# A change to a kernel

A Trainium2 kernel in raw Bass for eight cores. Each change is traced through the code before it is run; then its result is given, and at the end why.

## The inputs

The reference program's inputs, by name, type and shape, before any split over the cores:

~~~text
L0_attn_x: float32 [8, 2048, 1024]
L0_attn_Wq: float32 [1024, 1024]
L0_attn_Wk: float32 [1024, 1024]
L0_attn_Wv: float32 [1024, 1024]
L0_attn_Wo: float32 [1024, 1024]
L0_ffn_Ws1: float32 [1024, 4096]
L0_ffn_bs1: float32 [4096]
L0_ffn_Ws2: float32 [2048, 1024]
L0_ffn_bs2: float32 [1024]
L0_ffn_We1: float32 [12, 1024, 6144]
L0_ffn_be1: float32 [12, 6144]
L0_ffn_We2: float32 [12, 3072, 1024]
L0_ffn_be2: float32 [12, 1024]
L0_ffn_Wr: float32 [1024, 12]
L0_ffn_br: float32 [12]
~~~

## The kernel

This version passes the check below. Parts that the changes do not touch are left out, as marked.

~~~python
import numpy as np
import ml_dtypes
import concourse.bass as bass
import concourse.mybir as mybir
from concourse.bass_utils import run_bass_kernel_spmd
F32 = mybir.dt.float32
BF16 = mybir.dt.bfloat16
I32 = mybir.dt.int32
ALU = mybir.AluOpType
AF = mybir.ActivationFunctionType
AX = mybir.AxisListType
T = 2048
D = 1024
NT = T // 128
NF = D // 128
NQ = 4
QT = 512
E = 12
HS = 2048
HR = 3072
NSC = HS // 128
NRC = HR // 128
TAU = 1.5
EPS_LN = 1e-5
EPS_AT = 1e-12
B = 256
NB = (2 * T + E * (B - 1)) // B
NCH = NRC + NRC // 2
FAR = 1.0e6
PLACE = [28, 29, 30, 24, 25, 26, 27] + list(range(8, 24)) + list(range(8)) + list(range(31, 36))
CF_EPS = 0
CF_EAT = 1
CF_PID = 2
CF_DESC = 3
CF_THR = CF_DESC + E
NTHR = T // B - 1
CF_LT = CF_THR + NTHR
CF_IOE = CF_LT + E * E
CF_BLK = CF_IOE + E
CF_BR = CF_BLK + NB
CF_BS1 = CF_BR + E
NCF = CF_BS1 + 2 * NSC
def build_program():
    nc = bass.Bass("TRN2", target_bir_lowering=False)
    x_in = nc.dram_tensor("x", [T, D], F32, kind="ExternalInput").ap()
    wat = nc.dram_tensor("wat", [4, 128, NF * D], F32, kind="ExternalInput").ap()
    ws1 = nc.dram_tensor("ws1", [NSC, 128, 2048], F32, kind="ExternalInput").ap()
    ws2 = nc.dram_tensor("ws2", [NSC // 2, 128, 2048], F32, kind="ExternalInput").ap()
    we = nc.dram_tensor("we", [E * NCH * 128, 2048], F32, kind="ExternalInput").ap()
    be1 = nc.dram_tensor("be1", [E * 128, 2 * NRC], F32, kind="ExternalInput").ap()
    be2 = nc.dram_tensor("be2", [E, D], F32, kind="ExternalInput").ap()
    wr = nc.dram_tensor("wr", [128, NF * E], F32, kind="ExternalInput").ap()
    cf_in = nc.dram_tensor("cf", [128, NCF], F32, kind="ExternalInput").ap()
    bs2_in = nc.dram_tensor("bs2", [128, D], F32, kind="ExternalInput").ap()
    cb_in = nc.dram_tensor("cb", [128, 7 * 128], BF16, kind="ExternalInput").ap()
    out = nc.dram_tensor("out", [T, D], F32, kind="ExternalOutput").ap()
    x1d = nc.dram_tensor("x1d", [T, D], F32, kind="Internal").ap()
    xn2d = nc.dram_tensor("xn2d", [T, D], BF16, kind="Internal").ap()
    yshd = nc.dram_tensor("yshd", [T, D], F32, kind="Internal").ap()
    xg = nc.dram_tensor("xg", [NB * B, D], BF16, kind="Internal").ap()
    yg = nc.dram_tensor("yg", [NB * B, D], F32, kind="Internal").ap()
    stack = []
    def enter(cm):
        h = cm.__enter__()
        stack.append(cm)
        return h
    def sb(name, cols, dtype):
        return enter(nc.sbuf_tensor("t_" + name, [128, cols], dtype))
    def release(mark):
        while len(stack) > mark:
            stack.pop().__exit__(None, None, None)
    def sem(name):
        return enter(nc.semaphore(name))
    bank = [enter(nc.psum_tensor(f"b{i}", [128, 512], F32)) for i in range(8)]
    bank16 = [b.ap().bitcast(BF16) for b in bank]
    s_const = sem("s_const")
    s_ones = sem("s_ones")
    s_zero = sem("s_zero")
    s_xgz = sem("s_xgz")
    s_wr = sem("s_wr")
    s_wat = [sem(f"s_wat{i}") for i in range(4)]
    s_x = [sem(f"s_xi{i}") for i in range(2)]
    s_lst = sem("s_lst")
    s_lag = sem("s_lag")
    s_lsd = sem("s_lsd")
    s_lrs = sem("s_lrs")
    s_xn = sem("s_xn")
    s_ttr = sem("s_ttr")
    s_tev = sem("s_tev")
    s_pj = sem("s_pj")
    s_exp = sem("s_exp")
    s_min = sem("s_min")
    s_elu = sem("s_elu")
    s_pv = sem("s_pv")
    s_vev = sem("s_vev")
    s_sc = sem("s_sc")
    s_scev = sem("s_scev")
    s_nd = sem("s_nd")
    s_rc = sem("s_rc")
    s_dv = sem("s_dv")
    s_sb = sem("s_sb")
    s_po = sem("s_po")
    s_yev = sem("s_yev")
    s_t = sem("s_t")
    s_x1 = sem("s_x1")
    s_xn2 = sem("s_xn2")
    s_x1st = sem("s_x1st")
    s_xn2st = sem("s_xn2st")
    s_rl = sem("s_rl")
    s_lg = sem("s_lg")
    s_rt = sem("s_rt")
    s_sig = sem("s_sig")
    s_pos = sem("s_pos")
    s_xs = [sem(f"s_xs{i}") for i in range(2)]
    s_scat = [sem(f"s_scat{i}") for i in range(2)]
    s_ws1 = sem("s_ws1")
    s_ws2 = sem("s_ws2")
    s_sup = sem("s_sup")
    s_sgel = sem("s_sgel")
    s_sact = sem("s_sact")
    s_sdn = sem("s_sdn")
    s_ysh = sem("s_ysh")
    s_yshst = [sem(f"s_yshst{i}") for i in range(2)]
    s_wc = [sem(f"s_wc{i}") for i in range(NCH)]
    s_bi = [sem(f"s_bi{i}") for i in range(2)]
    s_b2 = [sem(f"s_b2_{i}") for i in range(2)]
    s_xb = [sem(f"s_xb{i}") for i in range(2)]
    s_xtr = sem("s_xtr")
    s_xT = sem("s_xT")
    s_up = sem("s_up")
    s_gel = sem("s_gel")
    s_act = sem("s_act")
    s_dn = sem("s_dn")
    s_ye = sem("s_ye")
    s_yst = sem("s_yst")
    s_g = [sem(f"s_g{i}") for i in range(2)]
    s_ld = [sem(f"s_ld{i}") for i in range(2)]
    s_fa = sem("s_fa")
    s_fb = sem("s_fb")
    s_fst = sem("s_fst")
    s_fag = sem("s_fag")
    s_fsd = sem("s_fsd")
    s_frs = sem("s_frs")
    s_fn = sem("s_fn")
    s_fo = sem("s_fo")
    s_out = [sem(f"s_out{i}") for i in range(2)]
    cf = sb("cf", NCF, F32)
    bs2 = sb("bs2c", D, F32)
    cb = sb("cb", 7 * 128, BF16)
    wrb = sb("wrb", NF * E, BF16)
    lg = sb("lg", NT * E, F32)
    slot1 = sb("slot1", NT, I32)
    slot2 = sb("slot2", NT, I32)
    w1 = sb("w1", NT, F32)
    w2 = sb("w2", NT, F32)
    idxw = sb("idxw", NB, I32)
    idxb = sb("idxb", NB, I32)
    idxe = sb("idxe", NB, I32)
    st = sb("st", 48, F32)
    mv = sb("mv", 8, F32)
    sd = sb("sd", 4, F32)
    rs = sb("rs", 4, F32)
    bi = [sb(f"bi{i}", 2 * NRC, F32) for i in range(2)]
    xb0 = sb("xb0", 2 * D, BF16)
    xT0 = sb("xT0", NF * B, BF16)
    idb, ones, upper, mask4 = cb[:, 0:128], cb[:, 128:256], cb[:, 256:384], cb[:, 384:896]
    top = len(stack)
    xn2T = sb("xn2T", NF * T, BF16)
    low = len(stack)
    watt = sb("watt", 4 * NF * D, BF16)
    xq = [sb(f"xq{i}", 4 * D, F32) for i in range(2)]
    xnb = sb("xnb", 4 * D, BF16)
    xn2b = sb("xn2b", 4 * D, BF16)
    xnT = sb("xnT", NF * QT, BF16)
    qk = sb("qk", 2 * NF * QT, BF16)
    vA = sb("vA", 4 * 16 * 65, BF16)
    ktok = sb("ktok", D, BF16)
    scT = sb("scT", 4 * 512, BF16)
    att = sb("att", D, BF16)
    Sf = sb("Sf", 8 * 65, F32)
    Sb = sb("Sb", 8 * 65, BF16)
    eb = sb("eb", 2 * 512, BF16)
    rcp = sb("rcp", 16, F32)
    ysb = qk.ap().bitcast(F32)
    attnT = xnT
    release(low)
    ws1b = sb("ws1b", NSC * 2048, BF16)
    xs = [sb(f"xs{i}", 4 * D, BF16) for i in range(2)]
    sb("hole", 3 * 2048, BF16)
    ws2b = sb("ws2b", NSC * D, BF16)
    sact = sb("sact", NSC * 512, BF16)
    sga = sb("sga", 2 * 512, F32)
    ysh = sb("ysh", 2 * D, F32)
    ra = sb("ra", NT * E, F32)
    rb = sb("rb", NT * E, F32)
    oh1 = sb("oh1", NT * E, F32)
    oh2 = sb("oh2", NT * E, F32)
    mb = sb("mb", NT * E, BF16)
    rm = sb("rm", 4 * NT, F32)
    rn = sb("rn", NB * E, F32)
    ro = sb("ro", 4 * E, F32)
    rp = sb("rp", 4 * NB, F32)
    release(top)
    wexp = sb("wexp", NCH * 2048, BF16)
    xb = [xb0, sb("xb1", 2 * D, BF16)]
    xT = [xT0, sb("xT1", NF * B, BF16)]
    act = sb("act", NRC * B, BF16)
    ga = sb("ga", 3 * B, F32)
    yb = sb("yb", 2 * D, F32)
    b2 = [sb(f"b2_{i}", D, F32) for i in range(2)]
    release(top)
    g1 = [sb(f"g1_{i}", D, F32) for i in range(2)]
    g2 = [sb(f"g2_{i}", D, F32) for i in range(2)]
    fy = [sb(f"fy{i}", D, F32) for i in range(2)]
    fx = [sb(f"fx{i}", D, F32) for i in range(2)]
    def head(g, h):
        return 4 * (g // 2) + h, g % 2
    def head_rows(hh):
        return slice(64 * hh, 64 * hh + 64)
    def tensor_program(t):
        t.wait_ge(s_const, 48)
        def transpose8(bk, src, count):
            for j in range(8):
                i = t.transpose(bank16[bk][:, j * 128:(j + 1) * 128], src(j), idb)
            i.then_inc(count, 1)
        for q in range(NQ):
            for i in range(4):
                k = 16 * q + i
                t.wait_ge(s_xn, 4 * q + i + 1)
                if k >= 2:
                    t.wait_ge(s_tev, k - 1)
                transpose8(2 + k % 2, lambda j: xnb[:, i * D + j * 128:i * D + (j + 1) * 128], s_ttr)
            t.wait_ge(s_tev, 16 * q + 4)
            for u in range(16):
                m, f = u // 8, u % 8
                if f == 0:
                    t.wait_ge(s_wat[m], 64)
                if u >= 2:
                    t.wait_ge(s_elu, 16 * q + u - 1)
                elif q > 0:
                    t.wait_ge(s_yev, 8 * q - 1 + u)
                for j in range(NF):
                    c0 = m * 8192 + j * D + f * 128
                    i = t.matmul(bank[u % 2][:, :], watt[:, c0:c0 + 128], xnT[:, j * QT:(j + 1) * QT],
                                 start=(j == 0), stop=(j == NF - 1))
                i.then_inc(s_pj, 1)
            t.wait_ge(s_wat[2], 64)
            for g in range(8):
                i4, h = g // 2, g % 2
                if g >= 2:
                    t.wait_ge(s_vev, 8 * q + g - 1)
                else:
                    t.wait_ge(s_elu, 16 * q + 15 + g)
                for j in range(NF):
# ... lines 255 to 315 left out
            for g in range(8):
                i4, h = g // 2, g % 2
                if g >= 2:
                    t.wait_ge(s_yev, 8 * q + g - 1)
                else:
                    t.wait_ge(s_vev, 8 * q + 7 + g)
                for j in range(NF):
# ... lines 323 to 341 left out
        def prefix_counts():
            t.wait_ge(s_rt, 14)
            t.matmul(bank[6][:, 0:NT * E], upper, mb[:, :], start=True, stop=False)
            for j in range(NT - 1):
                m = NT - 1 - j
                t.matmul(bank[6][:, (j + 1) * E:NT * E].rearrange("p (a b) -> p a b", a=m), ones,
                         mb[:, j * E:(j + 1) * E].unsqueeze(1).to_broadcast([128, m, E]),
                         start=False, stop=(j == NT - 2))
            for j in range(NT):
                i = t.matmul(bank[7][:, 0:E], ones, mb[:, j * E:(j + 1) * E], start=(j == 0), stop=(j == NT - 1))
            i.then_inc(s_pos, 1)
        for q in range(NQ):
            for sc in range(NSC):
                u = NSC * q + sc
                if q == 0:
                    t.wait_ge(s_ws1, 16 * NSC)
                if u >= 2:
                    t.wait_ge(s_sact, u - 1)
                for ag in range(2):
                    for j in range(NF):
                        c0 = sc * 2048 + ag * 1024 + j * 128
                        i = t.matmul(bank[2 * (u % 2) + ag][:, :], ws1b[:, c0:c0 + 128],
                                     xn2T[:, j * T + q * QT:j * T + (q + 1) * QT],
                                     start=(j == 0), stop=(j == NF - 1))
                i.then_inc(s_sup, 1)
                if u == 3:
                    prefix_counts()
            t.wait_ge(s_sact, NSC * (q + 1))
            t.wait_ge(s_ws2, 16 * NSC // 2)
            for g in range(8):
                i4, h = g // 2, g % 2
                if 8 * q + g >= 2:
                    t.wait_ge(s_ysh, 8 * q + g - 1)
                for sc in range(NSC):
                    i = t.matmul(bank[4 + g % 2][:, :], sact[:, sc * 512 + i4 * 128:sc * 512 + (i4 + 1) * 128],
                                 ws2b[:, sc * D + h * 512:sc * D + h * 512 + 512],
                                 start=(sc == 0), stop=(sc == NSC - 1))
                i.then_inc(s_sdn, 1)
        def gather_T(s, tt):
            k = 2 * s + tt
            if tt == 0:
                t.wait_ge(s_xb[s % 2], 16 * (s // 2 + 1))
            if k > 0:
                t.wait_ge(s_xT, k)
            transpose8(3, lambda j: xb[s % 2][:, tt * D + j * 128:tt * D + (j + 1) * 128], s_xtr)
        gather_T(0, 0)
        gather_T(0, 1)
        for s in range(NB):
# ... lines 390 to 406 left out
            if s > 0:
                t.wait_ge(s_ye, 4 * s)
            else:
                t.wait_ge(s_ysh, 8 * NQ)
            for sc in range(NRC):
                if sc % 2 == 0:
# ... lines 413 to 421 left out
    def scalar_program(a):
        a.wait_ge(s_const, 48)
        eps = cf[:, CF_EPS:CF_EPS + 1]
        def tev(k, dst):
            a.wait_ge(s_ttr, k + 1)
            a.activation(dst, bank16[2 + k % 2].rearrange("p (j c) -> p j c", j=8), AF.Copy).then_inc(s_tev, 1)
        def ln_sqrt(k):
            a.wait_ge(s_lag, k + 1)
            a.activation(sd[:, :], mv.ap().rearrange("p (i two) -> p i two", two=2)[:, :, 1], AF.Sqrt,
                         bias=eps).then_inc(s_lsd, 1)
        xnT_v = xnT.ap().rearrange("p (j c) -> p j c", j=8)
        xn2T_v = xn2T.ap().rearrange("p (j c) -> p j c", j=8)
        for q in range(NQ):
            ln_sqrt(3 * q)
            for i in range(4):
# ... lines 437 to 446 left out
            for c in range(4):
# ... lines 448 to 450 left out
                a.activation(xnT_v[:, :, c * 128:(c + 1) * 128],
                             bank16[2 + (k + 1) % 2].rearrange("p (j c) -> p j c", j=8), AF.Identity,
                             bias=cf[:, CF_EAT:CF_EAT + 1]).then_inc(s_tev, 1)
            for g in range(8):
                i4, h = g // 2, g % 2
# ... lines 456 to 466 left out
        a.activation(w1[:, :], rm[:, 2 * NT:3 * NT], AF.Sigmoid, scale=1.0 / TAU).then_inc(s_sig, 1)
        for u in range(NQ * NSC):
            sc = u % NSC
            a.wait_ge(s_sup, u + 1)
            a.activation(sga[:, (u % 2) * 512:(u % 2) * 512 + 512], bank[2 * (u % 2) + 1][:, :], AF.Gelu,
                         bias=cf[:, CF_BS1 + NSC + sc:CF_BS1 + NSC + sc + 1]).then_inc(s_sgel, 1)
        def xT_ev(s, tt):
            k = 2 * s + tt
            a.wait_ge(s_xtr, k + 1)
            a.activation(xT[s % 2].ap().rearrange("p (j c) -> p j c", j=8)[:, :, tt * 128:(tt + 1) * 128],
                         bank16[3].rearrange("p (j c) -> p j c", j=8), AF.Copy).then_inc(s_xT, 1)
        xT_ev(0, 0)
        xT_ev(0, 1)
        a.wait_ge(s_sdn, 8 * NQ)
        a.wait_ge(s_yshst[0], 8 * NT)
        a.wait_ge(s_yshst[1], 8 * NT)
# ... lines 483 to 499 left out
    def vector_program(v):
        v.wait_ge(s_const, 48)
        v.memset(vA[:, :], 1.0).then_inc(s_ones, 1)
        def ln(k, src):
            for i in range(4):
                for h in range(2):
                    z = v.bn_stats(st[:, (2 * i + h) * 6:(2 * i + h) * 6 + 6], src(i)[:, h * 512:h * 512 + 512])
            z.then_inc(s_lst, 1)
            v.wait_ge(s_lst, k + 1)
            for i in range(4):
                z = v.bn_aggr(mv[:, 2 * i:2 * i + 2], st[:, 12 * i:12 * i + 12])
            z.then_inc(s_lag, 1)
            v.wait_ge(s_lsd, k + 1)
            v.reciprocal(rs[:, :], sd[:, :]).then_inc(s_lrs, 1)
            v.wait_ge(s_lrs, k + 1)
        def tile(buf, i):
            return buf[:, i * D:(i + 1) * D]
        for q in range(NQ):
            x = xq[q % 2]
            v.wait_ge(s_x[q % 2], 16 * (q // 2 + 1))
# ... lines 520 to 522 left out
            for i in range(4):
                v.tensor_scalar(tile(xnb, i), tile(x, i), mv[:, 2 * i:2 * i + 1], rs[:, i:i + 1], ALU.subtract,
                                ALU.mult).then_inc(s_xn, 1)
            for u in range(16):
                e2 = eb[:, (u % 2) * 512:(u % 2) * 512 + 512]
                v.wait_ge(s_exp, 16 * q + u + 1)
                v.tensor_scalar(e2, e2, 1.0, None, ALU.min, ALU.bypass).then_inc(s_min, 1)
                v.wait_ge(s_min, 16 * q + u + 1)
                v.scalar_tensor_tensor(qk[:, u * QT:(u + 1) * QT], bank[u % 2][:, :], 1.0, e2, ALU.add,
                                       ALU.max).then_inc(s_elu, 1)
            for c in range(4):
                n = 4 * q + c
                for g in range(4):
                    v.wait_ge(s_sc, 6 * n + g + 1)
                    v.tensor_tensor(scT[:, g * 512:(g + 1) * 512], bank[4 + g % 2][:, :], mask4,
                                    ALU.mult).then_inc(s_scev, 1)
                if n > 0:
                    v.wait_ge(s_tev, 16 * q + 4 + 2 * c if c > 0 else 16 * (q - 1) + 12)
                for g in range(4):
                    nd = bank[6 + g % 2][:, 0:260].rearrange("p (h e) -> p h e", h=4)
# ... lines 543 to 547 left out
                    v.tensor_tensor(att[:, g // 2 * 512:(g // 2 + 1) * 512].rearrange(
                        "p (h two e) -> p h two e", h=4, two=2)[:, :, g % 2, :], nd[:, :, 0:64],
                                    rcp[:, 4 * g:4 * g + 4].unsqueeze(2).to_broadcast([128, 4, 64]),
                                    ALU.mult).then_inc(s_dv, 1)
                if n < NT - 1:
                    for p in range(2):
                        v.wait_ge(s_sc, 6 * n + 5 + p)
                        sf = Sf[:, p * 260:(p + 1) * 260]
                        if n == 0:
                            v.tensor_copy(sf, bank[4 + p][:, 0:260]).then_inc(s_scev, 1)
                        else:
                            v.tensor_tensor(sf, sf, bank[4 + p][:, 0:260], ALU.add).then_inc(s_scev, 1)
                    for p in range(2):
                        v.wait_ge(s_scev, 6 * n + 5 + p)
# ... lines 562 to 564 left out
            for i in range(4):
                v.tensor_scalar(tile(ysb, i), tile(ysb, i), mv[:, 2 * i:2 * i + 1], rs[:, i:i + 1], ALU.subtract,
                                ALU.mult).then_inc(s_t, 1)
            for i in range(4):
                v.wait_ge(s_t, 4 * q + i + 1)
                v.tensor_tensor(tile(x, i), tile(x, i), tile(ysb, i), ALU.add).then_inc(s_x1, 1)
            v.wait_ge(s_x1, 4 * (q + 1))
            ln(3 * q + 2, lambda i: tile(x, i))
# ... lines 573 to 575 left out
            for i in range(4):
                v.tensor_scalar(tile(xn2b, i), tile(x, i), mv[:, 2 * i:2 * i + 1], rs[:, i:i + 1], ALU.subtract,
                                ALU.mult).then_inc(s_xn2, 1)
            for i in range(4):
                n = 4 * q + i
                v.wait_ge(s_rl, n + 1)
                v.tensor_tensor(lg[:, n * E:(n + 1) * E], bank[6 + n % 2][:, 0:E], cf[:, CF_BR:CF_BR + E],
                                ALU.add).then_inc(s_lg, 1)
        def by_tile(buf):
            return buf[:, 0:NT * E].rearrange("p (n e) -> p n e", n=NT)
        def per_tile(ap):
            return ap.unsqueeze(2).to_broadcast([128, NT, E])
        def per_expert(ap):
            return ap.unsqueeze(1).to_broadcast([128, NT, E])
        lg3, ra3, rb3, oh13, oh23 = by_tile(lg), by_tile(ra), by_tile(rb), by_tile(oh1), by_tile(oh2)
        desc = per_expert(cf[:, CF_DESC:CF_DESC + E])
        m1, m2, dd, rk = (rm[:, i * NT:(i + 1) * NT] for i in range(4))
        v.wait_ge(s_lg, NT)
        v.wait_ge(s_xn2st, 16 * NQ)
        v.wait_ge(s_x1st, 16 * NQ)
        v.wait_ge(s_tev, 16 * NQ)
        v.tensor_reduce(m1, lg3, AX.X, ALU.max).then_inc(s_rt, 1)
        v.wait_ge(s_rt, 1)
        v.tensor_tensor(ra3, lg3, per_tile(m1), ALU.is_equal).then_inc(s_rt, 1)
        v.wait_ge(s_rt, 2)
        v.tensor_tensor(rb3, ra3, desc, ALU.mult).then_inc(s_rt, 1)
        v.wait_ge(s_rt, 3)
        v.tensor_reduce(rk, rb3, AX.X, ALU.max).then_inc(s_rt, 1)
        v.wait_ge(s_rt, 4)
        v.tensor_tensor(oh13, rb3, per_tile(rk), ALU.is_equal).then_inc(s_rt, 1)
        v.wait_ge(s_rt, 5)
        v.scalar_tensor_tensor(ra[:, :], oh1[:, :], -1e30, lg[:, :], ALU.mult, ALU.add).then_inc(s_rt, 1)
        v.wait_ge(s_rt, 6)
        v.tensor_reduce(m2, ra3, AX.X, ALU.max).then_inc(s_rt, 1)
        v.wait_ge(s_rt, 7)
        v.tensor_tensor(rb3, ra3, per_tile(m2), ALU.is_equal).then_inc(s_rt, 1)
        v.wait_ge(s_rt, 8)
        v.tensor_tensor(ra3, rb3, desc, ALU.mult).then_inc(s_rt, 1)
        v.wait_ge(s_rt, 9)
        v.tensor_reduce(rk, ra3, AX.X, ALU.max).then_inc(s_rt, 1)
        v.wait_ge(s_rt, 10)
        v.tensor_tensor(oh23, ra3, per_tile(rk), ALU.is_equal).then_inc(s_rt, 1)
        v.tensor_tensor(dd, m1, m2, ALU.subtract).then_inc(s_rt, 1)
        v.wait_ge(s_rt, 12)
        v.tensor_tensor(mb[:, :], oh1[:, :], oh2[:, :], ALU.add).then_inc(s_rt, 1)
        v.wait_ge(s_sig, 1)
        v.tensor_scalar(w2[:, :], w1[:, :], -1.0, 1.0, ALU.mult, ALU.add).then_inc(s_rt, 1)
        cmp7 = rn[:, 0:E * NTHR].rearrange("p (e k) -> p e k", e=E)
        more, start = ro[:, 0:E], ro[:, E:2 * E]
        pre12 = rn[:, 0:E * E].rearrange("p (e k) -> p e k", e=E)
        cmpb = rn[:, 0:NB * E].rearrange("p (b e) -> p b e", b=NB)
        ebk, fw, same, again = (rp[:, i * NB:(i + 1) * NB] for i in range(4))
        def place_slots(part):
            if part == 0:
                v.wait_ge(s_pos, 1)
                v.tensor_tensor(cmp7, bank[7][:, 0:E].unsqueeze(2).to_broadcast([128, E, NTHR]),
                                cf[:, CF_THR:CF_THR + NTHR].unsqueeze(1).to_broadcast([128, E, NTHR]),
                                ALU.is_gt).then_inc(s_rt, 1)
                v.wait_ge(s_rt, 15)
                v.tensor_reduce(more, cmp7, AX.X, ALU.add).then_inc(s_rt, 1)
                v.wait_ge(s_rt, 16)
                v.tensor_tensor(pre12, more.unsqueeze(1).to_broadcast([128, E, E]),
                                cf[:, CF_LT:CF_LT + E * E].rearrange("p (e k) -> p e k", e=E), ALU.mult).then_inc(s_rt, 1)
                v.wait_ge(s_rt, 17)
                v.tensor_reduce(start, pre12, AX.X, ALU.add).then_inc(s_rt, 1)
            elif part == 1:
                v.wait_ge(s_rt, 18)
                v.tensor_tensor(start, start, cf[:, CF_IOE:CF_IOE + E], ALU.add).then_inc(s_rt, 1)
                v.wait_ge(s_rt, 19)
                v.scalar_tensor_tensor(ra3, per_expert(start), float(B),
                                       bank[6][:, 0:NT * E].rearrange("p (n e) -> p n e", n=NT), ALU.mult,
                                       ALU.add).then_inc(s_rt, 1)
                v.wait_ge(s_rt, 20)
                v.tensor_tensor(rb3, oh13, ra3, ALU.mult).then_inc(s_rt, 1)
                v.wait_ge(s_rt, 21)
                v.tensor_reduce(m1, rb3, AX.X, ALU.add).then_inc(s_rt, 1)
            elif part == 2:
                v.wait_ge(s_rt, 22)
                v.tensor_tensor(rb3, oh23, ra3, ALU.mult).then_inc(s_rt, 1)
                v.wait_ge(s_rt, 23)
                v.tensor_reduce(m2, rb3, AX.X, ALU.add).then_inc(s_rt, 1)
                v.wait_ge(s_rt, 24)
                v.tensor_copy(slot1[:, :], m1).then_inc(s_rt, 1)
                v.tensor_copy(slot2[:, :], m2).then_inc(s_rt, 1)
            elif part == 3:
                v.tensor_tensor(cmpb, cf[:, CF_BLK:CF_BLK + NB].unsqueeze(2).to_broadcast([128, NB, E]),
                                start.unsqueeze(1).to_broadcast([128, NB, E]), ALU.is_ge).then_inc(s_rt, 1)
                v.wait_ge(s_rt, 27)
                v.tensor_reduce(ebk, cmpb, AX.X, ALU.add).then_inc(s_rt, 1)
                v.wait_ge(s_rt, 28)
                v.tensor_scalar(idxe[:, :], ebk, -1.0, None, ALU.add, ALU.bypass).then_inc(s_rt, 1)
                v.tensor_scalar(fw, ebk, 128.0, -128.0, ALU.mult, ALU.add).then_inc(s_rt, 1)
            elif part == 4:
                v.wait_ge(s_rt, 30)
                v.tensor_scalar(idxb[:, :], fw, cf[:, CF_PID:CF_PID + 1], None, ALU.add, ALU.bypass).then_inc(s_rt, 1)
                v.tensor_scalar(same, ebk, float(NCH * 128), float(-NCH * 128), ALU.mult, ALU.add).then_inc(s_rt, 1)
                v.wait_ge(s_rt, 32)
                v.tensor_scalar(fw, same, cf[:, CF_PID:CF_PID + 1], None, ALU.add, ALU.bypass).then_inc(s_rt, 1)
                v.tensor_tensor(again[:, 1:NB], ebk[:, 1:NB], ebk[:, 0:NB - 1], ALU.is_equal).then_inc(s_rt, 1)
            elif part == 5:
                v.wait_ge(s_rt, 34)
                v.scalar_tensor_tensor(fw[:, 1:NB], again[:, 1:NB], FAR, fw[:, 1:NB], ALU.mult, ALU.add).then_inc(s_rt, 1)
                v.wait_ge(s_rt, 35)
                v.tensor_copy(idxw[:, :], fw).then_inc(s_rt, 1)
        for q in range(NQ):
            for sc in range(NSC):
                u = NSC * q + sc
                v.wait_ge(s_sgel, u + 1)
                v.scalar_tensor_tensor(sact[:, sc * 512:(sc + 1) * 512], bank[2 * (u % 2)][:, :],
                                       cf[:, CF_BS1 + sc:CF_BS1 + sc + 1], sga[:, (u % 2) * 512:(u % 2) * 512 + 512],
                                       ALU.add, ALU.mult).then_inc(s_sact, 1)
                if 4 <= u < 10:
                    place_slots(u - 4)
            for g in range(8):
                i4, h = g // 2, g % 2
                n = 4 * q + i4
                c0 = (n % 2) * D + h * 512
                v.wait_ge(s_sdn, 8 * q + g + 1)
                if n >= 2:
                    v.wait_ge(s_yshst[n % 2], 16 * (n // 2))
                v.tensor_tensor(ysh[:, c0:c0 + 512], bank[4 + g % 2][:, :], bs2[:, h * 512:h * 512 + 512],
                                ALU.add).then_inc(s_ysh, 1)
        v.wait_ge(s_yshst[0], 8 * NT)
        v.wait_ge(s_yshst[1], 8 * NT)
        for s in range(NB):
            for c in range(NRC):
                u = NRC * s + c
                v.wait_ge(s_gel, u + 1)
                v.scalar_tensor_tensor(act[:, c * B:(c + 1) * B], bank[u % 3][:, 0:B], bi[s % 2][:, c:c + 1],
                                       ga[:, (u % 3) * B:(u % 3 + 1) * B], ALU.add, ALU.mult).then_inc(s_act, 1)
            v.wait_ge(s_dn, 12 * (s + 1))
            v.wait_ge(s_b2[s % 2], 16 * (s // 2 + 1))
            if s > 0:
                v.wait_ge(s_yst, 16 * s)
            for tt in range(2):
                for h in range(2):
                    v.tensor_tensor(yb[:, tt * D + h * 512:tt * D + h * 512 + 512], bank[4 + 2 * tt + h][:, :],
                                    b2[s % 2][:, h * 512:h * 512 + 512], ALU.add).then_inc(s_ye, 1)
        for n in range(NT):
            i = n % 2
            y = fy[i][:, :]
            v.wait_ge(s_ld[i], 32 * (n // 2 + 1))
            v.wait_ge(s_g[i], 32 * (n // 2 + 1))
            v.scalar_tensor_tensor(y, g1[i][:, :], w1[:, n:n + 1], y, ALU.mult, ALU.add).then_inc(s_fa, 1)
            v.wait_ge(s_fa, n + 1)
            v.scalar_tensor_tensor(y, g2[i][:, :], w2[:, n:n + 1], y, ALU.mult, ALU.add).then_inc(s_fb, 1)
            v.wait_ge(s_fb, n + 1)
            v.bn_stats(st[:, 12 * i:12 * i + 6], fy[i][:, 0:512])
            v.bn_stats(st[:, 12 * i + 6:12 * i + 12], fy[i][:, 512:1024]).then_inc(s_fst, 1)
            v.wait_ge(s_fst, n + 1)
            v.bn_aggr(mv[:, 2 * i:2 * i + 2], st[:, 12 * i:12 * i + 12]).then_inc(s_fag, 1)
            v.wait_ge(s_fsd, n + 1)
            v.reciprocal(rs[:, i:i + 1], sd[:, i:i + 1]).then_inc(s_frs, 1)
            v.wait_ge(s_frs, n + 1)
            v.tensor_scalar(y, y, mv[:, 2 * i:2 * i + 1], rs[:, i:i + 1], ALU.subtract, ALU.mult).then_inc(s_fn, 1)
            v.wait_ge(s_fn, n + 1)
            v.tensor_tensor(y, y, fx[i][:, :], ALU.add).then_inc(s_fo, 1)
    def gpsimd_program(g):
        def cast(dst, src, count):
            g.dma_start(dst, src).then_inc(count, 16)
        for m in range(4):
            for k in range(4):
                cast(watt[:, m * 8192 + k * 2048:m * 8192 + (k + 1) * 2048], wat[m, :, k * 2048:(k + 1) * 2048], s_wat[m])
            if m == 0:
                cast(wrb[:, :], wr[:, :], s_wr)
        for sc in range(NSC):
            if sc == 0:
                g.wait_ge(s_pj, 16 * NQ - 8)
            elif sc == 4:
                g.wait_ge(s_pj, 16 * NQ)
            elif sc == 8:
                g.wait_ge(s_pv, 8 * NQ)
            elif sc == 12:
                g.wait_ge(s_po, 8 * NQ)
            cast(ws1b[:, sc * 2048:(sc + 1) * 2048], ws1[sc], s_ws1)
        g.wait_ge(s_x1st, 16 * NQ)
        g.wait_ge(s_xn2st, 16 * NQ)
        g.wait_ge(s_ttr, 16 * NQ)
        for k in range(NSC // 2):
            cast(ws2b[:, k * 2048:(k + 1) * 2048], ws2[k], s_ws2)
        g.wait_ge(s_rt, 36)
        g.wait_ge(s_xgz, 16 * NB)
        for q in range(NQ):
            g.wait_ge(s_xs[q % 2], 16 * (q // 2 + 1))
            for i in range(4):
                n = 4 * q + i
                for slot in (slot1, slot2):
                    g.indirect_dma_start(
                        out=xg, out_offset=bass.IndirectOffsetOnAxis(ap=slot[:, n:n + 1], axis=0),
                        in_=xs[q % 2][:, i * D:(i + 1) * D], in_offset=None).then_inc(s_scat[q % 2], 16)
        def bias_up(s):
            g.indirect_dma_start(out=bi[s % 2][:, :], out_offset=None, in_=be1,
                                 in_offset=bass.IndirectOffsetOnAxis(ap=idxb[:, s:s + 1], axis=0)).then_inc(s_bi[s % 2], 16)
        def bias_down(s):
            g.indirect_dma_start(out=b2[s % 2][:, :], out_offset=None, in_=be2,
                                 in_offset=bass.IndirectOffsetOnAxis(ap=idxe[:, s:s + 1], axis=0)).then_inc(s_b2[s % 2], 16)
        last_row = g.alloc_register("last_row")
        g.reg_mov(last_row, E * NCH * 128 - 1)
        bias_up(0)
        for s in range(NB):
            for c in range(NCH):
                if s == 0:
                    if c == 3:
                        g.wait_ge(s_scat[0], 16 * 16)
                        g.wait_ge(s_scat[1], 16 * 16)
                    elif 7 <= c <= 23:
                        g.wait_ge(s_sup, NSC * (NQ - 1) + min(c - 6, NSC))
                    elif c == 31:
                        g.wait_ge(s_sdn, 8 * NQ)
                elif c < NRC:
                    g.wait_ge(s_up, NRC * (s - 1) + c + 1)
                else:
                    g.wait_ge(s_dn, 12 * (s - 1) + c - NRC + 1)
                g.indirect_dma_start(out=wexp[:, PLACE[c] * 2048:(PLACE[c] + 1) * 2048], out_offset=None, in_=we,
                                     in_offset=bass.IndirectOffsetOnAxis(ap=idxw[:, s:s + 1], axis=0),
                                     element_offset=c * 128 * 2048, bounds_check=last_row,
                                     oob_is_err=False).then_inc(s_wc[c], 16)
            if s == 0:
                g.wait_ge(s_yshst[0], 8 * NT)
                g.wait_ge(s_yshst[1], 8 * NT)
                bias_down(0)
            if s + 1 < NB:
                if s > 0:
                    g.wait_ge(s_ye, 4 * s)
                bias_up(s + 1)
                bias_down(s + 1)
        g.wait_ge(s_yst, 16 * NB)
        for n in range(NT):
            i = n % 2
            if n >= 2:
                g.wait_ge(s_fb, n - 1)
            for slot, dst in ((slot1, g1), (slot2, g2)):
                g.indirect_dma_start(out=dst[i][:, :], out_offset=None, in_=yg,
                                     in_offset=bass.IndirectOffsetOnAxis(ap=slot[:, n:n + 1], axis=0)).then_inc(s_g[i], 16)
    def sync_program(s):
        s.dma_start(cf[:, :], cf_in[:, :]).then_inc(s_const, 16)
        s.dma_start(cb[:, :], cb_in[:, :]).then_inc(s_const, 16)
        s.dma_start(bs2[:, :], bs2_in[:, :]).then_inc(s_const, 16)
        def quarter(dram, q):
            return dram[q * QT:(q + 1) * QT, :].rearrange("(i p) d -> p i d", p=128)
        def tiles(buf):
            return buf.ap().rearrange("p (i d) -> p i d", i=4)
        for q in range(2):
            s.dma_start(tiles(xq[q]), quarter(x_in, q)).then_inc(s_x[q], 16)
        s.wait_ge(s_zero, 1)
        for b in range(NB):
            s.dma_start(xg[b * B:(b + 1) * B, :].rearrange("(p i) d -> p (i d)", p=128),
                        xn2T[:, 0:2 * D]).then_inc(s_xgz, 16)
        for q in range(NQ):
            s.wait_ge(s_x1, 4 * (q + 1))
            s.dma_start(quarter(x1d, q), tiles(xq[q % 2])).then_inc(s_x1st, 16)
            s.wait_ge(s_xn2, 4 * (q + 1))
            s.dma_start(quarter(xn2d, q), tiles(xn2b)).then_inc(s_xn2st, 16)
            if q + 2 < NQ:
                s.wait_ge(s_x1st, 16 * (q + 1))
                s.dma_start(tiles(xq[q % 2]), quarter(x_in, q + 2)).then_inc(s_x[q % 2], 16)
        s.wait_ge(s_xn2st, 16 * NQ)
        s.wait_ge(s_tev, 16 * NQ)
        s.wait_ge(s_x1st, 16 * NQ)
        for q in range(2):
            s.dma_start(tiles(xs[q]), quarter(xn2d, q)).then_inc(s_xs[q], 16)
        for q in range(2, NQ):
            s.wait_ge(s_scat[q % 2], 128)
            s.dma_start(tiles(xs[q % 2]), quarter(xn2d, q)).then_inc(s_xs[q % 2], 16)
        for n in range(NT):
            if n == 8:
                s.wait_ge(s_scat[0], 256)
                s.wait_ge(s_scat[1], 256)
                s.dma_start(xb[0].ap().rearrange("p (i d) -> p i d", i=2),
                            xg[0:B, :].rearrange("(i p) d -> p i d", p=128)).then_inc(s_xb[0], 16)
            s.wait_ge(s_ysh, 2 * n + 2)
            s.dma_start(yshd[n * 128:(n + 1) * 128, :], ysh[:, (n % 2) * D:(n % 2 + 1) * D]).then_inc(s_yshst[n % 2], 16)
        def block_rows(dram, b):
            return dram[b * B:(b + 1) * B, :].rearrange("(i p) d -> p i d", p=128)
        s.wait_ge(s_yshst[0], 8 * NT)
        s.wait_ge(s_yshst[1], 8 * NT)
        s.dma_start(xb[1].ap().rearrange("p (i d) -> p i d", i=2), block_rows(xg, 1)).then_inc(s_xb[1], 16)
        for b in range(NB):
            if b + 2 < NB:
                s.wait_ge(s_xtr, 2 * (b + 1))
                s.dma_start(xb[b % 2].ap().rearrange("p (i d) -> p i d", i=2),
                            block_rows(xg, b + 2)).then_inc(s_xb[b % 2], 16)
            s.wait_ge(s_ye, 4 * (b + 1))
            s.dma_start(block_rows(yg, b), yb.ap().rearrange("p (i d) -> p i d", i=2)).then_inc(s_yst, 16)
        s.wait_ge(s_yst, 16 * NB)
        for n in range(NT + 2):
            i = n % 2
            if n >= 2:
                m = n - 2
                s.wait_ge(s_fo, m + 1)
                s.dma_start(out[m * 128:(m + 1) * 128, :], fy[i][:, :]).then_inc(s_out[i], 16)
            if n < NT:
                if n >= 2:
                    s.wait_ge(s_out[i], 16 * (n // 2))
                s.dma_start(fy[i][:, :], yshd[n * 128:(n + 1) * 128, :]).then_inc(s_ld[i], 16)
                s.dma_start(fx[i][:, :], x1d[n * 128:(n + 1) * 128, :]).then_inc(s_ld[i], 16)
        s.wait_ge(s_out[0], 16 * NT // 2)
        s.wait_ge(s_out[1], 16 * NT // 2)
    blk = nc.Block()
    block = blk.__enter__()
    @block.tensor
    def _(t):
        tensor_program(t)
    @block.vector
    def _(v):
        vector_program(v)
    @block.scalar
    def _(a):
        scalar_program(a)
    @block.gpsimd
    def _(g):
        g.memset(xn2T[:, 0:2 * D], 0.0).then_inc(s_zero, 1)
        gpsimd_program(g)
    @block.sync
    def _(s):
        sync_program(s)
    blk.__exit__(None, None, None)
    release(0)
    return nc
_CACHED = {}
def _consts(bs1, br):
    cf = np.zeros((128, NCF), dtype=np.float32)
    cf[:, CF_EPS] = EPS_LN
    cf[:, CF_EAT] = EPS_AT
    cf[:, CF_PID] = np.arange(128)
    cf[:, CF_DESC:CF_DESC + E] = np.arange(E, 0, -1)
    cf[:, CF_THR:CF_THR + NTHR] = B * np.arange(1, NTHR + 1)
    cf[:, CF_LT:CF_LT + E * E] = np.tril(np.ones((E, E)), -1).reshape(-1)
    cf[:, CF_IOE:CF_IOE + E] = np.arange(E)
    cf[:, CF_BLK:CF_BLK + NB] = np.arange(NB)
    cf[:, CF_BR:CF_BR + E] = br
    cf[:, CF_BS1:CF_BS1 + 2 * NSC] = bs1.reshape(2 * NSC, 128).T
    return cf
def _bf16_consts():
    cb = np.zeros((128, 7 * 128), dtype=np.float32)
    cb[:, 0:128] = np.eye(128)
    cb[:, 128:256] = 1.0
    cb[:, 256:384] = np.triu(np.ones((128, 128)), 1)
    for i in range(4):
        cb[:, 384 + i * 128:384 + (i + 1) * 128] = np.triu(np.ones((128, 128)))
    return cb.astype(ml_dtypes.bfloat16)
def _by_rows(w):
    k, n = w.shape
    return np.ascontiguousarray(w.reshape(k // 128, 128, n).transpose(1, 0, 2).reshape(128, -1))
def _gated(w, n):
    return w.reshape(NF, 128, 2, n, 128).transpose(3, 1, 2, 0, 4).reshape(n, 128, 2048)
def _down(w, n):
    return w.reshape(n // 2, 2, 128, D).transpose(0, 2, 1, 3).reshape(n // 2, 128, 2048)
def kernel(L0_attn_x, L0_attn_Wq, L0_attn_Wk, L0_attn_Wv, L0_attn_Wo,
# ... lines 925 to 937 left out
    shared = {
        "wat": np.stack([_by_rows(np.asarray(w, np.float32).T)
                         for w in (L0_attn_Wq, L0_attn_Wk, L0_attn_Wv, L0_attn_Wo)]),
        "ws1": np.ascontiguousarray(_gated(np.asarray(L0_ffn_Ws1, np.float32), NSC)),
        "ws2": np.ascontiguousarray(_down(np.asarray(L0_ffn_Ws2, np.float32), NSC)),
        "we": we.reshape(E * NCH * 128, 2048),
        "be1": np.ascontiguousarray(be1.reshape(E, 2 * NRC, 128).transpose(0, 2, 1).reshape(E * 128, 2 * NRC)),
        "be2": np.ascontiguousarray(np.asarray(L0_ffn_be2, np.float32)),
        "wr": _by_rows(np.asarray(L0_ffn_Wr, np.float32)),
        "cf": _consts(np.asarray(L0_ffn_bs1, np.float32), np.asarray(L0_ffn_br, np.float32)),
        "bs2": np.ascontiguousarray(np.broadcast_to(np.asarray(L0_ffn_bs2, np.float32)[None, :], (128, D))),
        "cb": _bf16_consts(),
    }
# ... lines 951 to 958 left out
~~~

## The check

Each version is built for the chip and then run in the instruction-level simulator with its race detector on. The run must end, and the outputs must be finite and agree with the reference within bounds. A version can fail by a data race, a semaphore race, a deadlock, NaN or inf, wrong values, a read of memory that it has not written, or a refusal by the build. The simulator fills memory that was never written with NaN and refuses most reads of bytes that still belong to an earlier tile.

## Change 1, to the kernel above

~~~diff
--- before.py
+++ after.py
@@ -110,6 +110,7 @@
     s_lg = sem("s_lg")
     s_rt = sem("s_rt")
     s_sig = sem("s_sig")
+    s_sp = sem("s_sp")
     s_pos = sem("s_pos")
     s_xs = [sem(f"s_xs{i}") for i in range(2)]
     s_scat = [sem(f"s_scat{i}") for i in range(2)]
@@ -198,7 +199,7 @@
     mb = sb("mb", NT * E, BF16)
     rm = sb("rm", 4 * NT, F32)
     rn = sb("rn", NB * E, F32)
-    ro = sb("ro", 4 * E, F32)
+    ro = sb("ro", 4 * E + 1, F32)
     rp = sb("rp", 4 * NB, F32)
     release(top)
     wexp = sb("wexp", NCH * 2048, BF16)
@@ -621,7 +622,9 @@
         v.wait_ge(s_sig, 1)
         v.tensor_scalar(w2[:, :], w1[:, :], -1.0, 1.0, ALU.mult, ALU.add).then_inc(s_rt, 1)
         cmp7 = rn[:, 0:E * NTHR].rearrange("p (e k) -> p e k", e=E)
-        more, start = ro[:, 0:E], ro[:, E:2 * E]
+        more, start, lone, extra = (ro[:, i * E:(i + 1) * E] for i in range(4))
+        used = ro[:, 4 * E:4 * E + 1]
+        lower = cf[:, CF_LT:CF_LT + E * E].rearrange("p (e k) -> p e k", e=E)
         pre12 = rn[:, 0:E * E].rearrange("p (e k) -> p e k", e=E)
         cmpb = rn[:, 0:NB * E].rearrange("p (b e) -> p b e", b=NB)
         ebk, fw, same, again = (rp[:, i * NB:(i + 1) * NB] for i in range(4))
@@ -634,11 +637,24 @@
                 v.wait_ge(s_rt, 15)
                 v.tensor_reduce(more, cmp7, AX.X, ALU.add).then_inc(s_rt, 1)
                 v.wait_ge(s_rt, 16)
-                v.tensor_tensor(pre12, more.unsqueeze(1).to_broadcast([128, E, E]),
-                                cf[:, CF_LT:CF_LT + E * E].rearrange("p (e k) -> p e k", e=E), ALU.mult).then_inc(s_rt, 1)
+                v.tensor_scalar(lone, more, 0.0, None, ALU.is_equal, ALU.bypass).then_inc(s_sp, 1)
+                v.tensor_reduce(used, more, AX.X, ALU.add).then_inc(s_sp, 1)
+                v.wait_ge(s_sp, 2)
+                v.tensor_tensor(pre12, lone.unsqueeze(1).to_broadcast([128, E, E]), lower, ALU.mult).then_inc(s_sp, 1)
+                v.wait_ge(s_sp, 3)
+                v.tensor_reduce(start, pre12, AX.X, ALU.add).then_inc(s_sp, 1)
+                v.wait_ge(s_sp, 4)
+                v.tensor_scalar(extra, start, used, float(NB - E), ALU.add, ALU.is_lt).then_inc(s_sp, 1)
+                v.wait_ge(s_sp, 5)
+                v.tensor_tensor(extra, extra, lone, ALU.mult).then_inc(s_sp, 1)
+            elif part == 1:
+                v.wait_ge(s_sp, 6)
+                v.tensor_tensor(more, more, extra, ALU.add).then_inc(s_sp, 1)
+                v.wait_ge(s_sp, 7)
+                v.tensor_tensor(pre12, more.unsqueeze(1).to_broadcast([128, E, E]), lower, ALU.mult).then_inc(s_rt, 1)
                 v.wait_ge(s_rt, 17)
                 v.tensor_reduce(start, pre12, AX.X, ALU.add).then_inc(s_rt, 1)
-            elif part == 1:
+            elif part == 2:
                 v.wait_ge(s_rt, 18)
                 v.tensor_tensor(start, start, cf[:, CF_IOE:CF_IOE + E], ALU.add).then_inc(s_rt, 1)
                 v.wait_ge(s_rt, 19)
@@ -649,7 +665,7 @@
                 v.tensor_tensor(rb3, oh13, ra3, ALU.mult).then_inc(s_rt, 1)
                 v.wait_ge(s_rt, 21)
                 v.tensor_reduce(m1, rb3, AX.X, ALU.add).then_inc(s_rt, 1)
-            elif part == 2:
+            elif part == 3:
                 v.wait_ge(s_rt, 22)
                 v.tensor_tensor(rb3, oh23, ra3, ALU.mult).then_inc(s_rt, 1)
                 v.wait_ge(s_rt, 23)
@@ -657,7 +673,7 @@
                 v.wait_ge(s_rt, 24)
                 v.tensor_copy(slot1[:, :], m1).then_inc(s_rt, 1)
                 v.tensor_copy(slot2[:, :], m2).then_inc(s_rt, 1)
-            elif part == 3:
+            elif part == 4:
                 v.tensor_tensor(cmpb, cf[:, CF_BLK:CF_BLK + NB].unsqueeze(2).to_broadcast([128, NB, E]),
                                 start.unsqueeze(1).to_broadcast([128, NB, E]), ALU.is_ge).then_inc(s_rt, 1)
                 v.wait_ge(s_rt, 27)
@@ -665,14 +681,14 @@
                 v.wait_ge(s_rt, 28)
                 v.tensor_scalar(idxe[:, :], ebk, -1.0, None, ALU.add, ALU.bypass).then_inc(s_rt, 1)
                 v.tensor_scalar(fw, ebk, 128.0, -128.0, ALU.mult, ALU.add).then_inc(s_rt, 1)
-            elif part == 4:
+            elif part == 5:
                 v.wait_ge(s_rt, 30)
                 v.tensor_scalar(idxb[:, :], fw, cf[:, CF_PID:CF_PID + 1], None, ALU.add, ALU.bypass).then_inc(s_rt, 1)
                 v.tensor_scalar(same, ebk, float(NCH * 128), float(-NCH * 128), ALU.mult, ALU.add).then_inc(s_rt, 1)
                 v.wait_ge(s_rt, 32)
                 v.tensor_scalar(fw, same, cf[:, CF_PID:CF_PID + 1], None, ALU.add, ALU.bypass).then_inc(s_rt, 1)
                 v.tensor_tensor(again[:, 1:NB], ebk[:, 1:NB], ebk[:, 0:NB - 1], ALU.is_equal).then_inc(s_rt, 1)
-            elif part == 5:
+            elif part == 6:
                 v.wait_ge(s_rt, 34)
                 v.scalar_tensor_tensor(fw[:, 1:NB], again[:, 1:NB], FAR, fw[:, 1:NB], ALU.mult, ALU.add).then_inc(s_rt, 1)
                 v.wait_ge(s_rt, 35)
@@ -684,7 +700,7 @@
                 v.scalar_tensor_tensor(sact[:, sc * 512:(sc + 1) * 512], bank[2 * (u % 2)][:, :],
                                        cf[:, CF_BS1 + sc:CF_BS1 + sc + 1], sga[:, (u % 2) * 512:(u % 2) * 512 + 512],
                                        ALU.add, ALU.mult).then_inc(s_sact, 1)
-                if 4 <= u < 10:
+                if 4 <= u < 11:
                     place_slots(u - 4)
             for g in range(8):
                 i4, h = g // 2, g % 2
@@ -759,6 +775,7 @@
             g.wait_ge(s_xs[q % 2], 16 * (q // 2 + 1))
             for i in range(4):
                 n = 4 * q + i
+                g.wait_ge(s_sup, min(12 + 2 * n, NSC) if n < 3 else NSC + 2 * (n - 2))
                 for slot in (slot1, slot2):
                     g.indirect_dma_start(
                         out=xg, out_offset=bass.IndirectOffsetOnAxis(ap=slot[:, n:n + 1], axis=0),
@@ -834,11 +851,12 @@
         s.wait_ge(s_x1st, 16 * NQ)
         for q in range(2):
             s.dma_start(tiles(xs[q]), quarter(xn2d, q)).then_inc(s_xs[q], 16)
-        for q in range(2, NQ):
-            s.wait_ge(s_scat[q % 2], 128)
-            s.dma_start(tiles(xs[q % 2]), quarter(xn2d, q)).then_inc(s_xs[q % 2], 16)
         for n in range(NT):
-            if n == 8:
+            if n == 4:
+                for q in range(2, NQ):
+                    s.wait_ge(s_scat[q % 2], 128)
+                    s.dma_start(tiles(xs[q % 2]), quarter(xn2d, q)).then_inc(s_xs[q % 2], 16)
+            elif n == 12:
                 s.wait_ge(s_scat[0], 256)
                 s.wait_ge(s_scat[1], 256)
                 s.dma_start(xb[0].ap().rearrange("p (i d) -> p i d", i=2),
~~~

### Trace

1. Hunks in order.
 - `s_sp = sem("s_sp")`: one new semaphore.
 - `ro` goes from `4 * E` to `4 * E + 1` columns, so `rp` moves up.
 - `more, start, lone, extra`, `used` and `lower` are views of `ro` and `cf`.
 - Part 0 of `place_slots` gains six instructions on `s_sp`. A new part 1 adds `extra` to `more` and rebuilds `start`.
 - The old parts 1 to 5 become 2 to 6, and the call range becomes `4 <= u < 11`.
 - gpsimd gains `g.wait_ge(s_sup, ...)` before each tile's two scatters.
 - sync moves the second loads of `xs` to n == 4 and the `xb[0]` load to n == 12.

2. Space. Constants in bytes: cf 996, bs2 4096, cb 1792, wrb 192, lg 768, the four slot and w tiles 256, idx 324, st/mv/sd/rs 256, bi 384, xb0 4096, xT0 4096: 17256. Second phase: xn2T 32768, ws1b 65536, xs 16384, hole 12288, ws2b 32768, sact 16384, sga 4096, ysh 8192, ra to oh2 3072, mb 384, rm 256, rn 1296, ro 196, rp 432: 194052. The sum is 211308. The Trainium skill's SBUF page gives 224 KiB less 16 KiB of scratch, about 208 KiB. Even 32-byte rounding adds under 200 bytes, so it fits. The semaphores number about 120 of the 256 on the core, of which some are reserved.

3. Does the move of `rp`, or the use of `ro`'s upper half, meet another phase? In the second phase `ro` begins 193440 bytes above `top`. First-phase `eb` lies at 191680 to 193728 and `rcp` follows to 193792, the end of that phase. The vector engine consumed both: `v.wait_ge(s_exp, ...)` orders the scalar writes and `s_min` the in-place minimum. Routing starts after `v.wait_ge(s_lg, NT)`, downstream of the whole attention phase. The third phase ends near 187392, below `ro`. No overlap is unordered.

4. Part 0, read by read. `cmp7` makes s_rt 15 and `more` 16, waited. `lone` and `used` both read finished `more`; s_sp reaches 2 and is waited. `pre12` rewrites `rn`, whose reader, the reduce into `more`, completed at 16. s_sp 3 gates the reduce into `start`, 4 gates `extra`, which reads `start` and `used`, and 5 gates the in-place product with `lone`, count 6. The skill's Vector page says same-engine read-after-write needs a semaphore; each such pair here has one.

5. Part 1. `v.wait_ge(s_sp, 6)`, then `more += extra`, count 7, waited. `pre12` is rewritten after its earlier reader (count 4) ended; it makes s_rt 17. After that wait the reduce overwrites `start`, whose old reader ended at 5, and makes 18. Part 2 waits for 18. All intermediate buffers are safe.

6. Do the later s_rt numbers still hold? Counts before part 0 are 14. Part 0 gives 15 and 16, part 1 gives 17 and 18, part 2 gives 19 to 22, part 3 23 to 26, part 4 27 to 30, part 5 31 to 34, part 6 35 and 36. `g.wait_ge(s_rt, 36)` is met at u = 10. Seven parts, u = 4 to 10, match the new range.

7. Operands. `used` is a float32 [128, 1] pointer scalar beside a float32 immediate, a form of scalar operand the skill's Vector page describes. `used` as the target of a reduce over [128, 12] is [128, 1]. All of these operands lie in SBUF. `bank[7]` is read only in part 0 and `bank[6]` only in part 2, both after `s_pos`; the shared expert uses banks 0 to 5, so the extra trip of delay meets no new PSUM writer before `gather_T`, which uses bank 3.

8. Meaning. NB is 7156 // 256 = 27 and NB - E = 15. `more` is the number of blocks past the first. A lone expert of rank r gets one more when r + used < 15, so extras are at most 15 - used and the blocks total at most 27. Since the original bound keeps used at most 15, no extra goes out when it is full. Example: used 9 and five lone experts gives ranks 0 to 4, sums 9 to 13, all granted; 12 + 14 = 26 blocks. `lower` is strict by `np.tril(..., -1)`, so `start` sums earlier experts only.

9. Is an added block harmful? Its xg rows were zeroed under `s_xgz`, and no slot points at its outputs. Its `ebk` equals its predecessor's, so `again` is 1 and FAR skips the weight reload, leaving the expert's weights in place. `start` of expert 11 is at most 26, so slots stay below 27 * 256. Placement stays injective and the combined values do not change.

10. The s_sup thresholds: n = 0, 1, 2 give 12, 14, 16; n = 3 gives 18; n = 7 gives 26; n = 11 gives 34; n = 15 gives 42. Total s_sup is 64. Later gpsimd waits start at 49, so the order is monotone. The weights `ws2` are issued before these waits, so `s_ws2` does not hang on them.

11. Can sync at n == 4 lock up? It has stored tiles 0 to 3, which lets quarter 0's down projection finish: tiles 2 and 3 need only stores 0 and 1. Tensor then runs quarter 1's up, s_sup 17 to 32, gated by `s_sact`. Tile 7 needs 26, so scatters 0 to 7 are issued and both `s_scat` reach 128. Sync loads quarters 2 and 3 and proceeds. Vector's tile 6 in `ysh` needs store 4, which follows. No cycle.

12. At n == 12 stores 0 to 11 are issued. Quarter 1's down needs stores through 5; quarter 2's up then brings s_sup to 48, past tile 15's 42. Tiles 12 to 15 read xs[1], loaded at n == 4. Both `s_scat` reach 256 while vector tile 14 alone waits for store 12. That clears too.

13. Could the 128 wait be met by other increments? Quarter 2's scatters wait `s_xs[0]` at 32, which only sync's load after its 128 wait supplies; quarter 3 likewise through `s_xs[1]`. Exactly eight scatters can fill each count, so all must have landed and the xs reload cannot overrun a scatter's read.

14. `xb[0]` is read by `gather_T(0, 0)` after `t.wait_ge(s_xb[0], 16)`; its load follows both 256 waits, so xg rows have landed. Weight chunks 0 to 2 go to places 28 to 30, the hole; chunk 3 waits for both 256 counts before entering xs. The loads from s_sup 49 on are unchanged.

15. Partly left out: kernel, scalar_program; the hidden lines do not carry the new names. The riskiest new access is the later reload of `xs` against the scatters, closed by `s.wait_ge(s_scat[q % 2], 128)`; the riskiest wait is sync's at n == 12, closed by s_sup reaching 48 against 42. No fault was found; a pass is expected.

Verdict before the run: it passes the check (chance of passing: 90 in 100).

### Result

The version passed the check. It also gave the right result on a Trainium2 chip.

## Why change 1 passed

A near version deadlocked:

~~~text
DeadlockException: Deadlock detected!
simulate(): machine quiescent with 5 timeline(s) still parked — deadlock:
  Core 0: PE waits for DVE, DVE waits for SP, SP waits for PL, PL waits for PE.
  Core 0: PE is stuck at I-3698 (EventSemaphore, just before kernel.py:377): s_ysh (Sem153) is 4 and must be >= 5. DVE I-22041 (TensorTensor, kernel.py:712) would add 1, but comes 1 instruction after I-22040, where DVE is stuck; 27 more instructions would add to it.
[cut]
~~~

From that version to this one:

~~~diff
--- before.py
+++ after.py
@@ -852,9 +852,10 @@
         for q in range(2):
             s.dma_start(tiles(xs[q]), quarter(xn2d, q)).then_inc(s_xs[q], 16)
-        for q in range(2, NQ):
-            s.wait_ge(s_scat[q % 2], 128)
-            s.dma_start(tiles(xs[q % 2]), quarter(xn2d, q)).then_inc(s_xs[q % 2], 16)
         for n in range(NT):
-            if n == 8:
+            if n == 4:
+                for q in range(2, NQ):
+                    s.wait_ge(s_scat[q % 2], 128)
+                    s.dma_start(tiles(xs[q % 2]), quarter(xn2d, q)).then_inc(s_xs[q % 2], 16)
+            elif n == 12:
                 s.wait_ge(s_scat[0], 256)
                 s.wait_ge(s_scat[1], 256)
~~~

The likeliest break was a circular wait. The new `g.wait_ge(s_sup, min(12 + 2 * n, NSC) if n < 3 else NSC + 2 * (n - 2))` makes scatters depend on the shared expert, which depends on `ysh` stores issued by sync.

In the near version sync waited `s_scat[0]` at 128 before its store loop. That takes both scatters of tiles 0 to 3, and tile 3 needs `s_sup` 18. Quarter 0 gives only 16. Its down projection waits for `s_ysh`; tile 2's first addition waits for `s_yshst[0]` at 16, a store sync had not issued. The message prints this ring, with `s_ysh` at 4 against 5.

Here the waits stand under `if n == 4:`, after stores 0 to 3 are issued. Quarter 0 then completes, and quarter 1 carries `s_sup` past tile 7's 26 towards 32, so both counts reach 128. At `elif n == 12:` quarter 2 has taken `s_sup` to 48 against tile 15's 42. By count the old `n == 8` would also clear (not run).

The original kernel placed the same reloads before its stores safely, because its scatters did not wait for `s_sup`. The deciding rule comes from code and message: no wait may precede the store that its own increments need.

The trace in hindsight. The forecast was right. Step 11 decided it: it puts stores 0 to 3 ahead of the 128 waits and tile 7's 26 inside quarter 1's range of 17 to 32. Step 12 does the same for 256, with 48 against 42. Step 15's list of left-out parts is short. Recounted: 211308 bytes, 120 semaphores, `s_rt` ending at 36, `s_sp` at 7, and at most 27 blocks. Step 15 names only `kernel` and `scalar_program` as partly left out, but `tensor_program` and `vector_program` have left-out lines too; the change touches none of those lines. The passing run settles, for the simulator, the doubt about both moved waits and the `xs` reload; the chip run also gave the right result.

To carry over. When scatters are newly paced by another engine's progress count, recheck each queue that waits for those scatters: every store of its own needed to reach the largest threshold among the scatters that the wait counts must be issued before that wait.
